# A change to a kernel

A Trainium2 kernel in raw Bass. Each change is traced through the code before it is run; then its result is given, and at the end why.

## The inputs

From the reference program:

~~~python
kernel_name = 'mk_cond_resid_d2_seqx_r2_8d4c5d'
~~~

The reference program's inputs, by name, type and shape:

~~~text
x: float32 [8, 1024, 512]
itok_BxS_0_999: int32 [8, 1024]
itok_BxS_0_4: int32 [8, 1024]
cond_512: float32 [8, 256]
cond_64: float32 [8, 64]
fside_Bx32_0: float32 [8, 32]
mask_BxS_ik0: int32 [8, 1024]
L0_cond_pw_g: float32 [500, 512]
L0_cond_pw_b: float32 [500, 512]
L0_cond_cp_g: float32 [5, 512]
L0_cond_cp_b: float32 [5, 512]
L0_cond_tm_g: float32 [5, 512]
L0_cond_tm_b: float32 [5, 512]
L0_cond_ms_g: float32 [3, 512]
L0_cond_ms_b: float32 [3, 512]
L0_cond_mem_W1: float32 [256, 512]
L0_cond_mem_b1: float32 [512]
L0_cond_mem_W2: float32 [512, 512]
L0_cond_mem_b2: float32 [512]
L0_cond_mem_g: float32 [512]
L0_cond_mem_be: float32 [512]
L0_cond_noi_W1: float32 [64, 512]
L0_cond_noi_b1: float32 [512]
L0_cond_noi_W2: float32 [512, 512]
L0_cond_noi_b2: float32 [512]
L0_cond_noi_g: float32 [512]
L0_cond_noi_be: float32 [512]
L0_cond_res_W1: float32 [32, 512]
L0_cond_res_b1: float32 [512]
L0_cond_res_W2: float32 [512, 512]
L0_cond_res_b2: float32 [512]
L0_cond_res_g: float32 [512]
L0_cond_res_be: float32 [512]
L0_cond_int_W1: float32 [3072, 512]
L0_cond_int_b1: float32 [512]
L0_cond_int_W2: float32 [512, 512]
L0_cond_int_b2: float32 [512]
L0_cond_int_g: float32 [512]
L0_cond_int_be: float32 [512]
L0_cond_aw: float32 [6]
L1_cond_weight: float32 [512, 512]
L1_cond_bias: float32 [512]
L1_cond_affine_w: float32 [512, 256]
L1_cond_affine_b: float32 [512]
~~~

## The kernel

This version passes the check below. Parts that the changes do not touch are left out, as marked.

~~~python
from contextlib import ExitStack
import concourse.bass as bass
from concourse import mybir
F32 = mybir.dt.float32
F32R = mybir.dt.float32r
I32 = mybir.dt.int32
ALU = mybir.AluOpType
ACT = mybir.ActivationFunctionType
AX = mybir.AxisListType
P = 128
D = 512
C = D // P
BATCH, SEQ = 8, 1024
TOKENS = BATCH * SEQ
TILES = TOKENS // P
GROUP = 512
TPG = GROUP // P
GROUPS = TOKENS // GROUP
KINDS, SCALES = 5, 3
QUAD = 32
TROWS = 3 * QUAD
EPS = 1e-5
DEMOD_EPS = 1e-8
CLAMP = 256.0
GAIN = 1.0 / 16.0
MAGIC = 1597463007.0
# ... lines 27 to 45 stand in the diff
def build(nc, x, x_turned, sel, idx_pw, idx_k, pw_table, cp_table, mlp_x, mem_w1, noi_w1, res_w1, mlp_w2, mlp_rows, row_src,
          tab_src, int_w1, int_w2, cols_in, b2_row, aw, weight_t, affine_t, eye, sel_cmp, out):
    with ExitStack() as ctx:
        def sb(name, shape, dt=F32):
            return ctx.enter_context(nc.sbuf_tensor(name, shape, dt))
        def sem(name):
            return ctx.enter_context(nc.semaphore(name))
        wname = ("t", "s", "h", "x", "w2", "l1")
        rname = ("a", "b", "c")
        with ExitStack() as before:
# ... lines 56 to 58 left out
            raw_w = {n: early(f"raw_{n}", [P, C, D]) for n in wname}
            tmp = {r: early(f"tmp_{r}", [P, C, GROUP]) for r in rname}
# ... lines 61 to 64 left out
        sum_r = sb("sum_r", [P, 2, GROUP], F32R)
        hi = {r: sb(f"hi_{r}", [P, C, GROUP], F32R) for r in rname}
        xT = sb("xT", [P, 2, C, GROUP])
        xt = sb("xt", [P, 2, D])
        gb = sb("gb", [P, GBUF, 2, D])
        gc = sb("gc", [P, GCBUF, D])
        ug = sb("ug", [P, C, GROUP])
        sq0 = sb("sq0", [P, GROUP])
        root = sb("root", [P, GROUP])
        sel_in = sb("sel_in", [TROWS, GROUP], I32)
# ... lines 75 to 81 stand in the diff
        half = sb("half", [P, 1])
        cols = sb("cols", [P, 6, C])
        b2c = sb("b2c", [P, 2, C])
        style = sb("style", [P, C, BATCH])
        dcoef = sb("dcoef", [P, C, BATCH])
# ... lines 87 to 93 stand in the diff
        mva = sb("mva", [P, 2, 2])
        vea = sb("vea", [P, 2, 1])
        ra = sb("ra", [P, 2, 1])
        soft = sb("soft", [P, 4, 6])
        wsm = soft[:, 3, :]
        ssum = sb("ssum", [P, C])
        bmv = sb("bmv", [P, 2])
        crow = sb("crow", [P, 4])
        w1_in, m_in = raw_w["x"], (early_hi["w2"], raw_w["w2"], early_hi["x"])
        stage_hi, stage_lo = early_hi["l1"], raw_w["l1"]
        row_raw = stage_hi[:, 0, 0:3 * C * QUAD]
# ... lines 105 to 114 left out
        row_hi = sum_r[:, 0, 0:3 * C * QUAD].rearrange("p (n c r) -> p n c r", n=3, c=C)
        row_lo = sum_r[:, 1, 0:3 * C * QUAD].rearrange("p (n c r) -> p n c r", n=3, c=C)
        brow = sq12[0:QUAD, 0, :]
        sq = (sq0[:], sq12[:, 0, :], sq12[:, 1, :], sq12[:, 0, :])
        pre = ctx.enter_context(nc.psum_tensor("pre", [P, C, GROUP], F32))
        uy = ctx.enter_context(nc.psum_tensor("uy", [P, 2, GROUP], F32))
        turn = ctx.enter_context(nc.psum_tensor("turn", [P, 2, GROUP], F32))
        ld = {n: sem(f"ld_{n}") for n in (
# ... lines 123 to 127 left out
        gb_loaded = [sem(f"gb_loaded_{u}") for u in range(GBUF)]
        gc_loaded = [sem(f"gc_loaded_{u}") for u in range(GCBUF)]
        out_stored = [sem(f"out_stored_{c}") for c in range(C)]
        aw_max, aw_exp, aw_ready = sem("aw_max"), sem("aw_exp"), sem("aw_ready")
        half_set, stat_set, vmat_set, vmat_ready = sem("half_set"), sem("stat_set"), sem("vmat_set"), sem("vmat_ready")
        tab_hi, tab_ready = {n: sem(f"tab_hi_{n}") for n in "ts"}, {n: sem(f"tab_ready_{n}") for n in "tsb"}
        row_hi_done, row_lo_done = sem("row_hi_done"), sem("row_lo_done")
        hi_done, lo_done = {n: sem(f"hi_done_{n}") for n in wname}, {n: sem(f"lo_done_{n}") for n in wname}
        mlp1_mm, mlp1_add, mlp_act, mlp_hT = sem("mlp1_mm"), sem("mlp1_add"), sem("mlp_act"), sem("mlp_hT")
        mlp2_mm, c_var, c_rs, c_ready, cT_ready = sem("mlp2_mm"), sem("c_var"), sem("c_rs"), sem("c_ready"), sem("cT_ready")
        table_mm, batch_mm = sem("table_mm"), {n: sem(f"batch_mm_{n}") for n in "rmn"}
        batch_copied, bias_ready = sem("batch_copied"), sem("bias_ready")
        style_ready, style_sq, l1_sq, dco_in, dco_ready = (
            sem(n) for n in ("style_ready", "style_sq", "l1_sq", "dco_in", "dco_ready"))
        wm_scaled, wn_added, wx_sum, w2_mean, b2_ready = (
# ... lines 143 to 154 stand in the diff
        x_hi, x_lo, xbe_done, pre_ready = sem("x_hi"), sem("x_lo"), sem("xbe_done"), sem("pre_ready")
        hid_raw, hid_hi, hid_lo = sem("hid_raw"), sem("hid_hi"), sem("hid_lo")
        u_ready, sq_done, y_ready = sem("u_ready"), sem("sq_done"), sem("y_ready")
        xq_done, x1_raw, x1_hi, x1_lo = sem("xq_done"), sem("x1_raw"), sem("x1_hi"), sem("x1_lo")
        clipped, y_done = sem("clipped"), sem("y_done")
        turn_filled, uy_read = sem("turn_filled"), sem("uy_read")
        uses = bank_uses()
        use_of = {u: k for k, u in enumerate(uses)}
# ... lines 163 to 165 left out
        def filled(eng, *use):
            eng.wait_ge(turn_filled, use_of[use] + 1)
            return turn[:, use_of[use] % 2, :]
        def last_read(use):
            k = use[0]
            if k in ("gt", "gs"):
                return (t_raw if k == "gt" else s_raw), use[1] * C + use[2] + 1
# ... lines 173 to 179 stand in the diff
            return x_stage[t] if t in x_stage else xt[:, t % 2, :]
        def xt_arrived(eng, t):
            if t in x_stage:
                eng.wait_ge(ld[f"x{t}"], 16)
# ... lines 184 to 190 left out
        def _(sp):
            def put(name, place, source):
                sp.dma_start(place, source).then_inc(ld[name], 16)
# ... lines 194 to 290 left out
        def _(pool):
# ... lines 292 to 304 left out
            def rstd_x(t):
                if t >= 4:
                    pool.wait_ge(a_done, t - 3)
                pool.wait_ge(x_var, t + 1)
                nc.gpsimd.tensor_tensor(stat[:, t % 4, 0:1], vex[:, t % 4, :], half[:], ALU.pow).then_inc(x_rstd, 1)
# ... lines 310 to 326 left out
            for i in range(GROUPS):
                f = (i + 1) * TPG
                more = i + 1 < GROUPS
# ... lines 330 to 338 left out
                if not i:
                    pool.wait_ge(c_var, 1)
                    nc.gpsimd.tensor_tensor(crow[0:TROWS, 3:4], crow[0:TROWS, 2:3], half[0:TROWS, :], ALU.pow).then_inc(c_rs, 1)
                    rstd_x(f)
                if more:
                    gather_gb(f + 2)
                    rstd_x(f + 1)
                    rstd_a(f)
                    gather_gc(f + 1)
# ... lines 348 to 355 stand in the diff
                nc.scalar.activation(w_hi[n][:], source, ACT.Copy, scale=scale).then_inc(hi_done[n], 1)
            def gate(t):
                act.wait_ge(q_done, t + 1)
                act.wait_ge(a_rstd, t + 1)
                nc.scalar.activation(gb[:, t % GBUF, 1, :], gb[:, t % GBUF, 0, :], ACT.Copy, scale=ra[:, t % 2, :]).then_inc(gate_done, 1)
            def split_t(i, c):
                act.wait_ge(t_raw, i * C + c + 1)
                nc.scalar.activation(hi["a"][:, c, :], tmp["a"][:, c, :], ACT.Copy).then_inc(t_hi, 1)
            def split_s(i, c):
                act.wait_ge(s_raw, i * C + c + 1)
                nc.scalar.activation(hi["b"][:, c, :], tmp["b"][:, c, :], ACT.Copy).then_inc(s_hi, 1)
            def split_h(i, j):
                bank = filled(act, "h", i, j)
                after(act, u_ready, i * C)
                nc.scalar.activation(hi["c"][:, :, j * P:(j + 1) * P], bank.rearrange("p (c t) -> p c t", c=C), ACT.Copy).then_inc(h_hi, 1)
# ... lines 371 to 378 left out
            def hidden(i, o):
                act.wait_ge(pre_ready, i * C + o + 1)
                act.wait_ge(h_used, i * C + o + 1)
                nc.scalar.activation(tmp["c"][:, o, :], pre[:, o, :], ACT.Silu, bias=biasc[:, o, i // 2:i // 2 + 1]).then_inc(hid_raw, 1)
                act.wait_ge(hid_raw, i * C + o + 1)
                nc.scalar.activation(hi["c"][:, o, :], tmp["c"][:, o, :], ACT.Copy).then_inc(hid_hi, 1)
            def u_out(i, o):
                act.wait_ge(u_ready, i * C + o + 1)
                if o < 3:
                    after(act, root_ready, i)
                else:
                    act.wait_ge(sq_added, 3 * i + 1)
                nc.scalar.activation(sq[o], uy[:, o % 2, :], ACT.Square, bias=b2c[:, 0, o:o + 1]).then_inc(sq_done, 1)
                after(act, y_done, (i - 1) * C + o + 1)
                nc.scalar.activation(ug[:, o, :], uy[:, o % 2, :], ACT.Identity, bias=b2c[:, 1, o:o + 1],
                                     scale=cols[:, COL_G, o:o + 1]).then_inc(uy_read, 1)
# ... lines 395 to 400 stand in the diff
            def split_x1(i, c):
                act.wait_ge(x1_raw, i * C + c + 1)
                act.wait_ge(t_used, min(i + 1, GROUPS - 1) * C + c + 1)
                nc.scalar.activation(hi["a"][:, c, :], xT[:, i % 2, c, :], ACT.Copy, scale=style[:, c, i // 2:i // 2 + 1]).then_inc(x1_hi, 1)
# ... lines 405 to 407 left out
                nc.scalar.activation(ug[:, o, :], uy[:, o % 2, :], ACT.Identity, bias=cols[:, COL_BIAS, o:o + 1],
                                     scale=dcoef[:, o, i // 2:i // 2 + 1]).then_inc(uy_read, 1)
# ... lines 410 to 416 stand in the diff
            split_rows(0)
# ... lines 418 to 450 stand in the diff
                    for c in range(C):
                        split_x1(i - 1, c)
                for c in range(C):
                    split_x(i, c)
                if not i:
                    act.wait_ge(ld["w_m"], 16)
                    nc.scalar.activation(wsum[:], wm_in, ACT.Copy, scale=wsm[:, 2:3]).then_inc(wm_scaled, 1)
# ... lines 458 to 461 left out
                    nc.scalar.activation(mh[0:QUAD, :], uy[0:QUAD, 0, :], ACT.Copy).then_inc(batch_copied, 1)
                    act.wait_ge(w2_mean, 1)
                    for c in range(C):
                        nc.scalar.activation(w_hi["w2"][:, c, :], raw_w["w2"][:, c, :], ACT.Identity, bias=ssum[:, c:c + 1]).then_inc(hi_done["w2"], 1)
                    act.wait_ge(ld["w_l1"], 16)
                    nc.scalar.activation(squares, raw_w["l1"], ACT.Square).then_inc(l1_sq, 1)
# ... lines 468 to 470 left out
                if more:
                    gate(n * TPG)
                if i:
                    y_out(i - 1, 2)
                if more:
                    gate(n * TPG + 1)
                if i:
                    y_out(i - 1, 3)
                if more:
# ... lines 480 to 508 stand in the diff
                y_out(i, o)
        @block.vector
        def _(dve):
# ... lines 512 to 516 left out
            def low(n, scale):
                dve.wait_ge(hi_done[n], 1)
                nc.vector.scalar_tensor_tensor(out=w_lo[n][:].rearrange(flat), in0=raw_w[n].rearrange(flat), scalar=scale,
                                               in1=w_hi[n][:].bitcast(F32).rearrange(flat), op0=ALU.mult, op1=ALU.subtract).then_inc(lo_done[n], 1)
            def x_moment(t):
                xt_arrived(dve, t)
                nc.vector.bn_stats(raw6[:, 0, :], xt_tile(t)).then_inc(x_stats, 1)
                dve.wait_ge(x_stats, t + 1)
                nc.vector.bn_aggr(mvx[:, t % 4, :], raw6[:, 0, :]).then_inc(x_moments, 1)
                dve.wait_ge(x_moments, t + 1)
                nc.vector.tensor_scalar(vex[:, t % 4, :], mvx[:, t % 4, 1:2], EPS, None, ALU.add).then_inc(x_var, 1)
            def expand_stat(t):
                dve.wait_ge(x_rstd, t + 1)
# ... lines 530 to 543 stand in the diff
                g, b = gb[:, t % GBUF, 0, :], gb[:, t % GBUF, 1, :]
                nc.vector.scalar_tensor_tensor(out=g, in0=xt_tile(t), scalar=mvx[:, t % 4, 0:1], in1=g,
                                               op0=ALU.subtract, op1=ALU.mult).then_inc(a1_done, 1)
                dve.wait_ge(a1_done, t + 1)
                nc.vector.scalar_tensor_tensor(out=g, in0=g, scalar=stat[:, t % 4, 0:1], in1=b,
                                               op0=ALU.mult, op1=ALU.add).then_inc(a_done, 1)
                dve.wait_ge(a_done, t + 1)
# ... lines 551 to 556 left out
            def second_norm(t):
                dve.wait_ge(gc_loaded[t % GCBUF], 16 * (t // GCBUF + 1))
                g = gb[:, t % GBUF, 0, :]
                nc.vector.scalar_tensor_tensor(out=g, in0=g, scalar=mva[:, t % 2, 0:1], in1=gc[:, t % GCBUF, :],
                                               op0=ALU.subtract, op1=ALU.mult).then_inc(q_done, 1)
            def pick_rows(i):
                bank = filled(dve, "rows", i)
                dve.wait_ge(sel_loaded, 16 * (i + 1))
                nc.vector.scalar_tensor_tensor(out=sel_in[:].bitcast(F32), in0=sel_in[:], scalar=cmp[:, 0:1], in1=bank[0:TROWS, :],
                                               op0=ALU.is_equal, op1=ALU.mult).then_inc(v_done, 1)
# ... lines 567 to 570 left out
            def make_t(i, c):
                bank = filled(dve, "gt", i, c)
                xT_arrived(dve, i, c)
                if i == 0:
                    dve.wait_ge(vmat_ready, 1)
                elif i == 1:
                    dve.wait_ge(t_used, C)
                else:
                    dve.wait_ge(y_ready, (i - 1) * C)
                nc.vector.tensor_tensor(tmp["a"][:, c, :], bank, xT[:, i % 2, c, :], ALU.mult).then_inc(t_raw, 1)
            def low_t(i, c):
                dve.wait_ge(t_hi, i * C + c + 1)
                nc.vector.tensor_tensor(lo["a"][:, c, :], tmp["a"][:, c, :], hi["a"][:, c, :].bitcast(F32), ALU.subtract).then_inc(t_lo, 1)
            def make_s(i, c):
                bank = filled(dve, "gs", i, c)
                xT_arrived(dve, i, c)
                after(dve, pre_ready, i * C)
                nc.vector.tensor_tensor(tmp["b"][:, c, :], bank, xT[:, i % 2, c, :], ALU.mult).then_inc(s_raw, 1)
            def low_s(i, c):
                dve.wait_ge(s_hi, i * C + c + 1)
                nc.vector.tensor_tensor(lo["b"][:, c, :], tmp["b"][:, c, :], hi["b"][:, c, :].bitcast(F32), ALU.subtract).then_inc(s_lo, 1)
            def low_h(i, j):
                bank = filled(dve, "h", i, j)
                dve.wait_ge(h_hi, i * TPG + j + 1)
                tok = slice(j * P, (j + 1) * P)
                nc.vector.tensor_tensor(lo["c"][:, :, tok], bank.rearrange("p (c t) -> p c t", c=C), hi["c"][:, :, tok].bitcast(F32),
                                        ALU.subtract).then_inc(h_lo, 1)
# ... lines 598 to 600 left out
            def low_hid(i, o):
                dve.wait_ge(hid_hi, i * C + o + 1)
                nc.vector.tensor_tensor(lo["c"][:, o, :], tmp["c"][:, o, :], hi["c"][:, o, :].bitcast(F32), ALU.subtract).then_inc(hid_lo, 1)
            def add_square(i, k):
                dve.wait_ge(sq_done, i * C + k + 1)
                after(dve, sq_added, 3 * i + k - 1)
                if k < 3:
                    nc.vector.tensor_tensor(sq0[:], sq0[:], sq[k], ALU.add).then_inc(sq_added, 1)
                else:
                    nc.vector.scalar_tensor_tensor(out=sq0[:], in0=sq[k], scalar=C * EPS, in1=sq0[:],
                                                   op0=ALU.add, op1=ALU.add).then_inc(sq_added, 1)
            def low_sum(i):
                dve.wait_ge(sum_hi, i + 1)
                nc.vector.tensor_tensor(sum_r[:, 1, :], sq0[:], sum_r[:, 0, :].bitcast(F32), ALU.subtract).then_inc(sum_lo, 1)
            def inverse_root(v, y, h, chain, done):
                chain(nc.vector.tensor_scalar(y.bitcast(I32), v.bitcast(I32), -0.5, MAGIC, ALU.mult, ALU.add))
                chain(nc.vector.tensor_tensor(h, y, y, ALU.mult))
                chain(nc.vector.tensor_tensor(h, v, h, ALU.mult))
                chain(nc.vector.scalar_tensor_tensor(out=h, in0=h, scalar=-10.0 / 3.0, in1=h, op0=ALU.add, op1=ALU.mult))
                chain(nc.vector.scalar_tensor_tensor(out=y, in0=h, scalar=5.0, in1=y, op0=ALU.add, op1=ALU.mult))
                chain(nc.vector.tensor_tensor(h, y, y, ALU.mult))
                chain(nc.vector.scalar_tensor_tensor(out=h, in0=h, scalar=-27.0 / 1024.0, in1=v, op0=ALU.mult, op1=ALU.mult))
                nc.vector.scalar_tensor_tensor(out=y, in0=h, scalar=9.0 / 16.0, in1=y, op0=ALU.add, op1=ALU.mult).then_inc(done, 1)
            root_steps = [0]
            def find_root(i):
                def chain(ins):
# ... lines 627 to 633 stand in the diff
                nc.vector.tensor_tensor(ug[:, c, :], ug[:, c, :], root[:], ALU.mult).then_inc(xq_done, 1)
                dve.wait_ge(xq_done, i * C + c + 1)
                dve.wait_ge(xbe_done, i * C + c + 1)
                nc.vector.tensor_tensor(xT[:, i % 2, c, :], ug[:, c, :], xT[:, i % 2, c, :], ALU.add).then_inc(x1_raw, 1)
            def low_x1(i, c):
                dve.wait_ge(x1_hi, i * C + c + 1)
                nc.vector.scalar_tensor_tensor(out=lo["a"][:, c, :], in0=xT[:, i % 2, c, :], scalar=style[:, c, i // 2:i // 2 + 1],
                                               in1=hi["a"][:, c, :].bitcast(F32), op0=ALU.mult, op1=ALU.subtract).then_inc(x1_lo, 1)
# ... lines 642 to 650 left out
            def finish(i, o):
                dve.wait_ge(uy_read, 8 * i + C + o + 1)
# ... lines 653 to 659 stand in the diff
            dve.wait_ge(ld["aw"], 16)
            link(nc.vector.tensor_reduce(soft[:, 2, 1:2], soft[:, 0, :], AX.X, ALU.max))
            nc.vector.tensor_scalar(soft[:, 2, 0:1], soft[:, 2, 1:2], -1.0, None, ALU.mult).then_inc(aw_max, 1)
            x_moment(1)
            expand_stat(0)
            x_moment(2)
            expand_stat(1)
            x_moment(3)
# ... lines 668 to 670 left out
            nc.vector.tensor_scalar(wsm, soft[:, 1, :], soft[:, 2, 3:4], None, ALU.mult).then_inc(aw_ready, 1)
# ... lines 672 to 674 left out
            for n in "ts":
                dve.wait_ge(tab_hi[n], 1)
                q = slice(QUAD, 2 * QUAD)
                nc.vector.tensor_tensor(tab[n][q, :], tab_raw[n][q, :], tab[n][q, :].bitcast(F32), ALU.subtract).then_inc(tab_ready[n], 1)
            dve.wait_ge(ld["cmp"], 16)
            pick_rows(0)
            low_rows(0)
            first_norm(0)
            second_norm(0)
            make_t(0, 0)
            make_t(0, 1)
            low("t", wsm[:, 1:2])
# ... lines 687 to 724 stand in the diff
                    dve.wait_ge(ld["mrows"], 16)
                    nc.vector.tensor_tensor(mh, uy[0:TROWS, 0, :], mrows[:, 0, :], ALU.add).then_inc(mlp1_add, 1)
                first_norm(f - 1)
                low_h(i, 2)
                if not i:
                    bank = filled(dve, "mlp_h")
                    nc.vector.tensor_copy(mhT.rearrange("p c r -> p (c r)"), bank[:, 0:C * TROWS]).then_inc(mlp_hT, 1)
                second_norm(f - 1)
                low_h(i, 3)
                if not i:
                    bank = filled(dve, "styles")
                    dve.wait_ge(ld["cols"], 16)
# ... lines 737 to 750 left out
                if not i:
# ... lines 752 to 761 left out
                    for m in range(3):
                        quad = slice(QUAD * m, QUAD * (m + 1))
                        src = bank[:, 0:C * TROWS].rearrange("p (c r) -> p c r", c=C)[:, :, quad]
# ... lines 765 to 781 left out
                    nc.vector.tensor_tensor(biasc[:], bank[:, 0:C * QUAD].rearrange("p (c r) -> p c r", c=C)[:, :, 0:BATCH],
                                            cols[:, COL_B1, :].unsqueeze(2).to_broadcast([P, C, BATCH]), ALU.add).then_inc(bias_ready, 1)
                    dve.wait_ge(ld["w_w2"], 16)
                    link(nc.vector.tensor_reduce(ssum[:], raw_w["w2"], AX.X, ALU.add))
                    nc.vector.tensor_scalar(ssum[:], ssum[:], -1.0 / D, None, ALU.mult).then_inc(w2_mean, 1)
                    for c in range(C):
                        dve.wait_ge(hi_done["w2"], c + 1)
                        nc.vector.scalar_tensor_tensor(out=w_lo["w2"][:, c, :], in0=raw_w["w2"][:, c, :], scalar=ssum[:, c:c + 1],
                                                       in1=w_hi["w2"][:, c, :].bitcast(F32), op0=ALU.add, op1=ALU.subtract).then_inc(lo_done["w2"], 1)
                    x_moment(f)
# ... lines 792 to 803 stand in the diff
                if more:
                    second_norm(f + 1)
                    x_moment(f + 2)
# ... lines 807 to 843 stand in the diff
                                            ALU.add).then_inc(dco_in, 1)
                    dve.wait_ge(dco_in, 1)
                    inverse_root(small[:, 1], dcoef[:], small[:, 0], link, dco_ready)
                    low("l1", 1.0)
            i = GROUPS - 1
            add_square(i, 3)
            low_sum(i)
# ... lines 851 to 855 left out
        def _(pe):
            place = [0]
            def fill(*use):
                k = place[0]
                assert uses[k] == use, (uses[k], use)
                place[0] += 1
                if k >= 2:
                    pe.wait_ge(*last_read(uses[k - 2]))
                return turn[:, k % 2, :]
            def transposes(bank, src, rows_in, width):
# ... lines 866 to 880 stand in the diff
                if i == 0:
                    pe.wait_ge(tab_ready[which], 1)
                pe.matmul(bank, tab[which][:, c * P:(c + 1) * P], rows[:], start=True, stop=True).then_inc(turn_filled, 1)
            def turn_h(i, j):
                bank = fill("h", i, j)
                t = i * TPG + j
                pe.wait_ge(gate_done, t + 1)
                transposes(bank, gb[:, t % GBUF, 1, :], P, P)
# ... lines 889 to 896 stand in the diff
                pe.wait_ge(hi_sem, hi_n)
                for o in range(C):
# ... lines 899 to 906 left out
                for o in range(C):
                    last = pe.matmul(pre[:, o, :], w_hi[n][:, c, o * P:(o + 1) * P], lo[ring][:, c, :], start=False, stop=False)
                last.then_inc(used, 1)
# ... lines 910 to 915 left out
            def offsets(i):
                for o in range(C):
                    last = pe.matmul(pre[:, o, :], tab["b"][:, o * P:(o + 1) * P], rows[:], start=False, stop=False)
                last.then_inc(b_used, 1)
            def unit_x(i, o):
                if i == 0 and o == 0:
                    pe.wait_ge(lo_done["x"], 1)
                cut = slice(o * P, (o + 1) * P)
                for c in range(C):
                    pe.wait_ge(x_lo, i * C + c + 1)
                    pe.matmul(pre[:, o, :], w_hi["x"][:, c, cut], hi["b"][:, c, :], start=False, stop=False)
                    pe.matmul(pre[:, o, :], w_lo["x"][:, c, cut], hi["b"][:, c, :], start=False, stop=False)
                    last = pe.matmul(pre[:, o, :], w_hi["x"][:, c, cut], lo["b"][:, c, :], start=False, stop=c == C - 1)
                last.then_inc(pre_ready, 1)
# ... lines 930 to 935 left out
            def unit_u(i, o):
                if i == 0 and o == 0:
                    pe.wait_ge(lo_done["w2"], C)
                cut = slice(o * P, (o + 1) * P)
                bank = uy_bank(8 * i + o)
                for c in range(C):
                    pe.wait_ge(hid_hi, i * C + c + 1)
                    pe.matmul(bank, w_hi["w2"][:, c, cut], hi["c"][:, c, :], start=c == 0, stop=False)
                    pe.matmul(bank, w_lo["w2"][:, c, cut], hi["c"][:, c, :], start=False, stop=False)
                    pe.wait_ge(hid_lo, i * C + c + 1)
                    last = pe.matmul(bank, w_hi["w2"][:, c, cut], lo["c"][:, c, :], start=False, stop=c == C - 1)
                last.then_inc(u_ready, 1)
            def unit_y(i, o):
# ... lines 949 to 952 left out
                for c in range(C):
# ... lines 954 to 957 left out
                    last = pe.matmul(bank, w_hi["l1"][:, c, cut], lo["a"][:, c, :], start=False, stop=c == C - 1)
                last.then_inc(y_ready, 1)
            def mlp_first():
                pe.wait_ge(ld["mx"], 16)
                pe.wait_ge(ld["w1"], 48)
                for m, chunks, k in ((2, (3,), 32), (1, (2,), 64), (0, (0, 1), P)):
                    for c in chunks:
                        last = pe.matmul(uy[QUAD * m:QUAD * (m + 1), 0, :], mx[0:k, c, :], w1_in[0:k, c, :],
                                         start=c == chunks[0], stop=c == chunks[-1])
                last.then_inc(mlp1_mm, 1)
            def mlp_second():
                pe.wait_ge(mlp_hT, 1)
                for m in range(3):
                    pe.wait_ge(ld[f"m{m}"], 16)
                    quad = slice(QUAD * m, QUAD * (m + 1))
                    for c in range(C):
                        last = pe.matmul(uy[quad, 0, :], mhT[:, c, quad], m_in[m][:, c, :], start=c == 0, stop=c == C - 1)
                    last.then_inc(mlp2_mm, 1)
            def style_cols():
                bank = fill("styles")
                pe.wait_ge(ld["aff"], 16)
                for o in range(C):
                    for k in range(2):
                        last = pe.matmul(bank[:, o * BATCH:(o + 1) * BATCH], aff_raw[:, k, o * P:(o + 1) * P], mx[:, k, 0:BATCH],
                                         start=k == 0, stop=k == 1)
                last.then_inc(turn_filled, 1)
            def offset_table():
                pe.wait_ge(row_lo_done, 1)
                names = "tsh"
                for k, n in enumerate(names):
                    for c in range(C):
                        pe.matmul(uy[0:QUAD, 1, :], row_hi[:, k, c, :], w_hi[n][:, c, :], start=k == 0 and c == 0, stop=False)
                        pe.matmul(uy[0:QUAD, 1, :], row_hi[:, k, c, :], w_lo[n][:, c, :], start=False, stop=False)
                        last = pe.matmul(uy[0:QUAD, 1, :], row_lo[:, k, c, :], w_hi[n][:, c, :], start=False,
                                         stop=k == 2 and c == C - 1)
                last.then_inc(table_mm, 1)
            def batch_rows():
                pe.wait_ge(cT_ready, 3)
                for n, m, w in (("r", 2, wr_in), ("m", 0, wm_in), ("n", 1, wn_in)):
                    pe.wait_ge(ld[f"w_{n}"], 16)
                    for c in range(C):
                        last = pe.matmul(uy[0:QUAD, 0, :], mhT[:, c, QUAD * m:QUAD * (m + 1)], w[:, c, :],
                                         start=n == "r" and c == 0, stop=n == "n" and c == C - 1)
                    last.then_inc(batch_mm[n], 1)
# ... lines 1002 to 1004 left out
            def demod():
                bank = fill("dcoef")
                pe.wait_ge(l1_sq, 1)
                pe.wait_ge(style_sq, 1)
                for o in range(C):
                    for c in range(C):
                        last = pe.matmul(bank[:, o * BATCH:(o + 1) * BATCH], squares[:, c, o * P:(o + 1) * P], small[:, 0, c, :],
                                         start=c == 0, stop=c == C - 1)
# ... lines 1013 to 1037 stand in the diff
                if not i:
                    bank = fill("mlp_h")
                    pe.wait_ge(mlp_act, 1)
                    transposes(bank, mh, TROWS, TROWS)
                turn_h(i, 3)
# ... lines 1043 to 1050 left out
                if not i:
                    bank = fill("mlp_c")
                    pe.wait_ge(c_ready, 1)
                    transposes(bank, mh, TROWS, TROWS)
                    offset_table()
# ... lines 1056 to 1078 stand in the diff
            for o in range(C):
                unit_y(GROUPS - 1, o)
def kernel(**inputs):
# ... lines 1082 to 1114 left out
        for k, row in enumerate(("b1", "b2", "g", "be")):
# ... lines 1116 to 1143 left out
~~~

## The check

Each version is built for the chip and then run in the instruction-level simulator with its race detector on. The run must end, and the outputs must be finite and agree with the reference within bounds. A version can fail by a data race, a semaphore race, a deadlock, NaN or inf, wrong values, a read of memory that it has not written, or a refusal by the build. The simulator fills memory that was never written with NaN and refuses most reads of bytes that still belong to an earlier tile.

## Change 1, to the kernel above

~~~diff
--- before.py
+++ after.py
@@ -27,19 +27,19 @@
 COL_G, COL_BE, COL_B2, COL_BIAS, COL_AFFB, COL_B1 = range(6)
 GBUF, GCBUF = 3, 1
 def bank_uses():
-    uses = [("rows", 0)] + [("gt", 0, c) for c in range(C)] + [("gs", 0, 0), ("gs", 0, 1)]
+    uses = [("rows", 0)] + [("gt", 0, c) for c in range(3)]
     for i in range(GROUPS):
-        uses += [("gs", i, 2), ("h", i, 0)]
+        uses += [("gt", i, 3), ("gs", i, 0), ("gs", i, 1), ("h", i, 0)]
         if i:
             uses += [("var", i - 1)]
-        uses += [("gs", i, 3), ("h", i, 1), ("h", i, 2)]
+        uses += [("gs", i, 2), ("h", i, 1), ("gs", i, 3), ("h", i, 2)]
         if not i:
             uses += [("mlp_h",)]
         uses += [("h", i, 3)]
         if not i:
             uses += [("styles",), ("mlp_c",), ("batch",)]
         if i + 1 < GROUPS:
-            uses += [("rows", i + 1)] + [("gt", i + 1, c) for c in range(C)] + [("gs", i + 1, 0), ("gs", i + 1, 1)]
+            uses += [("rows", i + 1)] + [("gt", i + 1, c) for c in range(3)]
         if not i:
             uses += [("dcoef",)]
     return uses + [("var", GROUPS - 1)]
@@ -75,7 +75,7 @@
         rows = sb("rows", [TROWS, GROUP], F32R)
         tab = {n: sb(f"tab_{n}", [TROWS, D], F32R) for n in "tsb"}
         ident = sb("ident", [P, P])
-        vmat = sb("vmat", [P, P], F32R)
+        vmat = sb("vmat", [P, 2], F32R)
         cmp = sb("cmp", [TROWS, 1])
         pw_ids = sb("pw_ids", [P, TILES], I32)
         k_ids = sb("k_ids", [P, TILES], I32)
@@ -87,7 +87,7 @@
         biasc = sb("biasc", [P, C, BATCH])
         small = sb("small", [P, 2, C, BATCH])
         stat = sb("stat", [P, 4, 4])
-        expand = sb("expand", [P, 2, 3, 4, 8])
+        expand = sb("expand", [P, 4, 3, 4, 8])
         raw6 = sb("raw6", [P, 3, 6])
         mvx = sb("mvx", [P, 4, 2])
         vex = sb("vex", [P, 4, 1])
@@ -143,12 +143,12 @@
             sem(n) for n in ("wm_scaled", "wn_added", "wx_sum", "w2_mean", "b2_ready"))
         step = sem("step")
         x_stats, x_moments, x_var, x_rstd, x_shift = (sem(n) for n in ("x_stats", "x_moments", "x_var", "x_rstd", "x_shift"))
-        e_ready, e_used, a1_done, a_done = sem("e_ready"), sem("e_used"), sem("a1_done"), sem("a_done")
+        e_ready, a1_done, a_done = sem("e_ready"), sem("a1_done"), sem("a_done")
         a_stats, a_moments, a_var, a_rstd = sem("a_stats"), sem("a_moments"), sem("a_var"), sem("a_rstd")
         q_done, gate_done, h_hi, h_lo = sem("q_done"), sem("gate_done"), sem("h_hi"), sem("h_lo")
         v_done, rows_hi, rows_ready, b_used = sem("v_done"), sem("rows_hi"), sem("rows_ready"), sem("b_used")
-        sq_added, sum_hi, sum_lo, root_step, root_ready = (
-            sem(n) for n in ("sq_added", "sum_hi", "sum_lo", "root_step", "root_ready"))
+        sq_added, sum_hi, sum_lo, var_read, root_step, root_ready = (
+            sem(n) for n in ("sq_added", "sum_hi", "sum_lo", "var_read", "root_step", "root_ready"))
         t_raw, t_hi, t_lo, t_used = sem("t_raw"), sem("t_hi"), sem("t_lo"), sem("t_used")
         s_raw, s_hi, s_lo, s_used = sem("s_raw"), sem("s_hi"), sem("s_lo"), sem("s_used")
         h_used = sem("h_used")
@@ -173,7 +173,7 @@
             if k == "h":
                 return h_lo, use[1] * TPG + use[2] + 1
             if k in ("var", "rows"):
-                return (root_ready if k == "var" else v_done), use[1] + 1
+                return (var_read if k == "var" else v_done), use[1] + 1
             return {"mlp_h": (mlp_hT, 1), "styles": (style_ready, 1), "mlp_c": (cT_ready, 3), "batch": (bias_ready, 1),
                     "dcoef": (dco_in, 1)}[k]
         def xt_tile(t):
@@ -348,8 +348,8 @@
                     rstd_a(f + 1)
                     gather_gc(f + 2)
                     rstd_x(f + 2)
+                    rstd_x(f + 3)
                     rstd_a(f + 2)
-                    rstd_x(f + 3)
         @block.scalar
         def _(act):
             def high(n, source, scale):
@@ -395,6 +395,9 @@
             def split_sum(i):
                 act.wait_ge(sq_added, 3 * i + 3)
                 nc.scalar.activation(sum_r[:, 0, :], sq0[:], ACT.Copy).then_inc(sum_hi, 1)
+            def read_var(i):
+                bank = filled(act, "var", i)
+                nc.scalar.activation(sq[2], bank, ACT.Copy).then_inc(var_read, 1)
             def add_be(i, c):
                 act.wait_ge(x_lo, i * C + c + 1)
                 nc.scalar.activation(xT[:, i % 2, c, :], xT[:, i % 2, c, :], ACT.Identity, bias=cols[:, COL_BE, c:c + 1]).then_inc(xbe_done, 1)
@@ -410,7 +413,7 @@
             act.wait_ge(aw_max, 1)
             nc.scalar.activation(soft[:, 1, :], soft[:, 0, :], ACT.Exp, bias=soft[:, 2, 0:1]).then_inc(aw_exp, 1)
             act.wait_ge(vmat_set, 1)
-            nc.scalar.activation(vmat[:], tmp["a"][:, 0, 0:P], ACT.Copy).then_inc(vmat_ready, 1)
+            nc.scalar.activation(vmat[:], tmp["a"][:, 0, 0:2], ACT.Copy).then_inc(vmat_ready, 1)
             for n in "ts":
                 act.wait_ge(ld[f"tab_{n}"], 16)
                 nc.scalar.activation(tab[n][:], tab_raw[n], ACT.Copy).then_inc(tab_hi[n], 1)
@@ -418,33 +421,40 @@
             act.wait_ge(aw_ready, 1)
             act.wait_ge(ld["w_t"], 16)
             high("t", raw_w["t"], wsm[:, 1:2])
-            for c in range(C):
-                split_t(0, c)
+            split_t(0, 0)
+            split_t(0, 1)
             gate(0)
-            act.wait_ge(ld["w_s"], 16)
-            high("s", raw_w["s"], wsm[:, 5:6])
-            split_s(0, 0)
             gate(1)
-            act.wait_ge(ld["row"], 16)
-            nc.scalar.activation(row_hi, row_raw.rearrange("p (n c r) -> p n c r", n=3, c=C), ACT.Copy).then_inc(row_hi_done, 1)
-            gate(2)
-            act.wait_ge(ld["w_h"], 16)
-            high("h", raw_w["h"], wsm[:, 0:1])
             for i in range(GROUPS):
                 n, more = i + 1, i + 1 < GROUPS
                 if i:
                     u_out(i - 1, 3)
+                split_t(i, 2)
+                if i:
+                    split_sum(i - 1)
+                split_t(i, 3)
+                if not i:
+                    act.wait_ge(ld["w_s"], 16)
+                    high("s", raw_w["s"], wsm[:, 5:6])
+                split_s(i, 0)
                 split_s(i, 1)
+                split_h(i, 0)
+                if i:
+                    read_var(i - 1)
+                else:
+                    act.wait_ge(ld["row"], 16)
+                    nc.scalar.activation(row_hi, row_raw.rearrange("p (n c r) -> p n c r", n=3, c=C), ACT.Copy).then_inc(row_hi_done, 1)
                 split_s(i, 2)
-                split_h(i, 0)
-                if i:
-                    split_sum(i - 1)
+                if not i:
+                    gate(2)
+                split_h(i, 1)
                 split_s(i, 3)
-                split_h(i, 1)
-                if not i:
+                split_h(i, 2)
+                if not i:
+                    act.wait_ge(ld["w_h"], 16)
+                    high("h", raw_w["h"], wsm[:, 0:1])
                     act.wait_ge(mlp1_add, 1)
                     nc.scalar.activation(mh, mh, ACT.Silu).then_inc(mlp_act, 1)
-                split_h(i, 2)
                 gate(i * TPG + 3)
                 split_h(i, 3)
                 if i:
@@ -480,29 +490,30 @@
                     gate(n * TPG + 2)
                 if not i:
                     act.wait_ge(bias_ready, 1)
-                hidden(i, 0)
-                hidden(i, 1)
+                for o in range(C):
+                    hidden(i, o)
                 if more:
                     split_rows(n)
-                hidden(i, 2)
-                hidden(i, 3)
                 if not i:
                     act.wait_ge(b2_ready, 1)
-                for o in range(3):
-                    if more:
-                        split_t(n, o)
-                    u_out(i, o)
-                    add_be(i, o)
+                u_out(i, 0)
+                if more:
+                    split_t(n, 0)
+                u_out(i, 1)
+                add_be(i, 0)
+                if more:
+                    split_t(n, 1)
+                add_be(i, 1)
+                u_out(i, 2)
+                add_be(i, 2)
                 add_be(i, 3)
-                if more:
-                    split_t(n, 3)
-                    split_s(n, 0)
                 if not i:
                     filled(act, "dcoef")
                     high("l1", raw_w["l1"], 1.0)
             i = GROUPS - 1
             u_out(i, 3)
             split_sum(i)
+            read_var(i)
             for c in range(C):
                 split_x1(i, c)
             for o in range(C):
@@ -530,14 +541,10 @@
                 nc.vector.scalar_tensor_tensor(out=stat[:, t % 4, 1:2], in0=mvx[:, t % 4, 0:1], scalar=-1.0, in1=stat[:, t % 4, 0:1],
                                                op0=ALU.mult, op1=ALU.mult).then_inc(x_shift, 1)
                 dve.wait_ge(x_shift, t + 1)
-                if t >= 2:
-                    b, j = (t - 2) // TPG, (t - 2) % TPG
-                    if j < TPG - 1:
-                        dve.wait_ge(e_used, b * (TPG - 1) + j + 1)
-                    else:
-                        dve.wait_ge(turn_filled, use_of["rows", b] + 1)
+                if t >= TPG:
+                    dve.wait_ge(turn_filled, use_of["rows", t // TPG - 1] + 1)
                 src = stat[:, t % 4, :].unsqueeze(1).unsqueeze(3).to_broadcast([P, 3, 4, 8])
-                nc.vector.tensor_copy(expand[:, t % 2], src).then_inc(e_ready, 1)
+                nc.vector.tensor_copy(expand[:, t % 4], src).then_inc(e_ready, 1)
             def first_norm(t):
                 dve.wait_ge(x_rstd, t + 1)
                 dve.wait_ge(gb_loaded[t % GBUF], 16 * (t // GBUF + 1))
@@ -627,7 +634,8 @@
                     root_steps[0] += 1
                     ins.then_inc(root_step, 1)
                     dve.wait_ge(root_step, root_steps[0])
-                inverse_root(filled(dve, "var", i), root[:], sq0[:], chain, root_ready)
+                dve.wait_ge(var_read, i + 1)
+                inverse_root(sq[2], root[:], sq0[:], chain, root_ready)
             def make_x1(i, c):
                 dve.wait_ge(uy_read, 8 * i + c + 1)
                 dve.wait_ge(root_ready, i + 1)
@@ -653,7 +661,7 @@
                 nc.vector.tensor_scalar(ug[:, o, :], ug[:, o, :], CLAMP, -CLAMP, ALU.min, ALU.max).then_inc(clipped, 1)
                 dve.wait_ge(clipped, i * C + o + 1)
                 nc.vector.tensor_tensor(xT[:, i % 2, o, :], ug[:, o, :], xT[:, i % 2, o, :], ALU.add).then_inc(y_done, 1)
-            nc.vector.memset(tmp["a"][:, 0, 0:P], 1.0 / D).then_inc(vmat_set, 1)
+            nc.vector.memset(tmp["a"][:, 0, 0:2], 1.0 / D).then_inc(vmat_set, 1)
             link(nc.vector.memset(stat[:, :, 2:3], 1.0))
             link(nc.vector.memset(stat[:, :, 3:4], 0.0))
             x_moment(0)
@@ -687,38 +695,40 @@
             low_t(0, 0)
             make_t(0, 2)
             low_t(0, 1)
-            make_t(0, 3)
-            low_t(0, 2)
-            make_s(0, 0)
-            low_t(0, 3)
-            make_s(0, 1)
             first_norm(1)
             second_norm(1)
-            low("s", wsm[:, 5:6])
-            low_s(0, 0)
-            first_norm(2)
-            dve.wait_ge(row_hi_done, 1)
-            nc.vector.tensor_tensor(row_lo, row_raw.rearrange("p (n c r) -> p n c r", n=3, c=C), row_hi.bitcast(F32),
-                                    ALU.subtract).then_inc(row_lo_done, 1)
-            second_norm(2)
             for i in range(GROUPS):
                 n, more = i + 1, i + 1 < GROUPS
                 f = n * TPG
+                low_t(i, 2)
+                if i:
+                    add_square(i - 1, 3)
+                make_t(i, 3)
+                make_s(i, 0)
+                if i:
+                    low_sum(i - 1)
+                low_t(i, 3)
+                if not i:
+                    low("s", wsm[:, 5:6])
+                low_s(i, 0)
+                make_s(i, 1)
+                low_h(i, 0)
+                low_s(i, 1)
                 make_s(i, 2)
-                if i:
-                    add_square(i - 1, 3)
-                low_s(i, 1)
-                low_h(i, 0)
-                if i:
-                    low_sum(i - 1)
-                low_s(i, 2)
                 if i and more:
                     x_moment(f)
                 if i:
                     find_root(i - 1)
+                else:
+                    first_norm(2)
+                    dve.wait_ge(row_hi_done, 1)
+                    nc.vector.tensor_tensor(row_lo, row_raw.rearrange("p (n c r) -> p n c r", n=3, c=C), row_hi.bitcast(F32),
+                                            ALU.subtract).then_inc(row_lo_done, 1)
+                    second_norm(2)
+                low_h(i, 1)
                 make_s(i, 3)
+                low_s(i, 2)
                 low_s(i, 3)
-                low_h(i, 1)
                 if not i:
                     low("h", wsm[:, 0:1])
                     dve.wait_ge(mlp1_mm, 1)
@@ -792,12 +802,12 @@
                 if more:
                     x_moment(f + 1)
                     expand_stat(f)
+                    expand_stat(f + 1)
                     first_norm(f)
                 if i:
                     finish(i - 1, 0)
                 if more:
                     second_norm(f)
-                    expand_stat(f + 1)
                     first_norm(f + 1)
                 if i:
                     finish(i - 1, 1)
@@ -807,37 +817,31 @@
                 if i:
                     finish(i - 1, 2)
                 if more:
+                    x_moment(f + 3)
                     expand_stat(f + 2)
                     first_norm(f + 2)
-                    x_moment(f + 3)
+                    expand_stat(f + 3)
                 if i:
                     finish(i - 1, 3)
                 if more:
                     second_norm(f + 2)
-                    expand_stat(f + 3)
-                    pick_rows(n)
                 low_hid(i, 0)
                 low_hid(i, 1)
+                low_hid(i, 2)
+                if more:
+                    pick_rows(n)
+                low_hid(i, 3)
                 if more:
                     low_rows(n)
-                low_hid(i, 2)
-                low_hid(i, 3)
-                if more:
                     make_t(n, 0)
-                    make_t(n, 1)
                     low_t(n, 0)
                 add_square(i, 1)
                 if more:
+                    make_t(n, 1)
                     low_t(n, 1)
+                add_square(i, 2)
+                if more:
                     make_t(n, 2)
-                    make_t(n, 3)
-                add_square(i, 2)
-                if more:
-                    low_t(n, 2)
-                    make_s(n, 0)
-                    low_t(n, 3)
-                    make_s(n, 1)
-                    low_s(n, 0)
                 if not i:
                     bank = filled(dve, "dcoef")
                     nc.vector.tensor_scalar(small[:, 1], bank[:, 0:C * BATCH].rearrange("p (c b) -> p c b", c=C), DEMOD_EPS, None,
@@ -866,15 +870,13 @@
                 for c in range(C):
                     last = pe.transpose(bank[:, c * width:c * width + rows_in], src[:, c * P:(c + 1) * P], ident[0:rows_in, 0:rows_in])
                 last.then_inc(turn_filled, 1)
-            def rows_in(i, js=range(TPG)):
-                for j in js:
-                    if j == 0:
-                        rows_bank[0] = fill("rows", i)
+            def rows_in(i):
+                bank = fill("rows", i)
+                for j in range(TPG):
                     pe.wait_ge(e_ready, i * TPG + j + 1)
-                    last = pe.transpose(rows_bank[0][0:TROWS, j * P:(j + 1) * P],
-                                        expand[:, j % 2].rearrange("p q s k -> p (q s k)"), ident[:])
-                    last.then_inc(e_used if j < TPG - 1 else turn_filled, 1)
-            rows_bank = [None]
+                    src = expand[:, j].rearrange("p q s k -> p (q s k)")
+                    last = pe.transpose(bank[0:TROWS, j * P:(j + 1) * P], src, ident[:])
+                last.then_inc(turn_filled, 1)
             def gain(which, i, c):
                 bank = fill("g" + which, i, c)
                 pe.wait_ge(rows_ready, i + 1)
@@ -889,8 +891,8 @@
             def variance(i):
                 bank = fill("var", i)
                 pe.wait_ge(sum_lo, i + 1)
-                pe.matmul(bank, vmat[:], sum_r[:, 0, :], start=True, stop=False)
-                pe.matmul(bank, vmat[:], sum_r[:, 1, :], start=False, stop=True).then_inc(turn_filled, 1)
+                pe.matmul(bank, vmat[:, 0:1].to_broadcast([P, P]), sum_r[:, 0, :], start=True, stop=False)
+                pe.matmul(bank, vmat[:, 0:1].to_broadcast([P, P]), sum_r[:, 1, :], start=False, stop=True).then_inc(turn_filled, 1)
             def by_chunk(n, i, c, ring, hi_sem, hi_n, lo_sem, lo_n, used, first=False):
                 if i == 0 and c == 0:
                     pe.wait_ge(hi_done[n], 1)
@@ -1013,25 +1015,26 @@
                 last.then_inc(turn_filled, 1)
             pe.wait_ge(ld["ident"], 16)
             rows_in(0)
-            for c in range(C):
+            for c in range(3):
                 gain("t", 0, c)
-            gain("s", 0, 0)
-            gain("s", 0, 1)
             for i in range(GROUPS):
                 n, more = i + 1, i + 1 < GROUPS
                 unit_t(i, 0)
-                gain("s", i, 2)
+                gain("t", i, 3)
+                gain("s", i, 0)
                 unit_t(i, 1)
+                gain("s", i, 1)
                 turn_h(i, 0)
                 unit_t(i, 2)
                 if i:
                     variance(i - 1)
+                gain("s", i, 2)
                 unit_t(i, 3)
-                gain("s", i, 3)
+                turn_h(i, 1)
                 if not i:
                     mlp_first()
                 unit_s(i, 0)
-                turn_h(i, 1)
+                gain("s", i, 3)
                 unit_s(i, 1)
                 turn_h(i, 2)
                 unit_s(i, 2)
@@ -1056,23 +1059,17 @@
                     batch_rows()
                     pe.wait_ge(tab_ready["b"], 1)
                     offsets(0)
-                    for o in range(C):
-                        unit_x(i, o)
-                    rows_in(n)
                 else:
                     for o in range(C):
                         unit_y(i - 1, o)
-                        if more:
-                            rows_in(n, (o,))
-                    for o in range(C):
-                        unit_x(i, o)
                 for o in range(C):
-                    if more:
+                    unit_x(i, o)
+                if more:
+                    rows_in(n)
+                for o in range(C):
+                    unit_u(i, o)
+                    if more and o < 3:
                         gain("t", n, o)
-                    unit_u(i, o)
-                if more:
-                    gain("s", n, 0)
-                    gain("s", n, 1)
                 if not i:
                     demod()
             variance(GROUPS - 1)
~~~

### Trace

1. The hunks, in order.
- `bank_uses`: new order of the two `turn` banks.
- `vmat`: [P, P] to [P, 2]. `expand`: 2 slots to 4.
- Semaphores: `e_used` goes, `var_read` comes. `last_read` of "var" becomes `var_read`.
- Pool: `rstd_x(f + 3)` moves before `rstd_a(f + 2)`.
- ScalarE: new `read_var` copies the variance bank to `sq[2]`; the `vmat` copy shrinks; splits, gates and `add_be` are reordered.
- VectorE: `expand_stat` has a new wait and slot; `find_root` reads `sq[2]`; the memset shrinks; the main order changes.
- TensorE: `rows_in` is whole again, `variance` takes a broadcast stationary operand, and gains and turns are reordered.

2. Does PE's fill order match `uses`? The prologue fills rows 0, gt 0,0 to gt 0,2. An iteration fills gt3, gs0, gs1, h0, var(i-1), gs2, h1, gs3, h2, [mlp_h], h3, [styles, mlp_c, batch], rows n, gt n,0 to n,2, [dcoef]; the last is var(GROUPS-1). The list has the same sequence. The place of the "styles" call and the batch fill is left out, but that part is unchanged. `assert uses[k] == use` holds on what is printed.

3. Can the bank waits close a cycle in a middle trip, i = 5? A fill waits for the last read two places back.
- gt3 and gs0 wait for `t_raw` 22 and 23, made at the end of trip 4.
- gs1 waits for make_t(5,3). VectorE first does low_t(5,2) (needs split_t 2, after u_out(4,3)) and add_square(4,3). Both need only PE's finished `unit_u(4,3)`.
- var waits for make_s(5,1) and `sum_lo` 5. VectorE reaches low_sum(4) after add_square(4,3), and ScalarE does split_sum(4) after split_t(5,2).
- gs2 waits for low_h(5,0), whose split_h follows split_s(5,1), fed by make_s(5,1).
- h1 waits for `var_read` 5, and `read_var(4)` follows split_h(5,0).
- find_root(4) follows make_s(5,2), whose gs2 was filled after var. gs3 waits for gs2, h2 for h1, and low_h(5,1) precedes make_s(5,3). h3 waits for gs3.
All edges point backward in the orders.

4. End of the trip. PE: unit_x, rows_in(n), then unit_u. VectorE: low_hid 0 to 2, pick_rows(n), low_hid 3. `unit_u` needs `hid_lo` of all chunks, hence pick_rows, hence rows_in, which stands before unit_u. `rows_in` needs `e_ready` 4n+4, and expand_stat(f+3) stands before the low_hid calls. split_rows(n) follows all `hidden` calls, so low_hid(i,3) has its `hid_hi`. gain t(n,0) follows unit_u 0 and needs `rows_ready`, from low_rows after low_hid 3. low_t(n,0) gets split_t after u_out(i,0), and add_square(i,1) gets u_out(i,1) next. No cycle.

5. First trip, i = 0. VectorE's low("s") waits for `hi_done["s"]`; ScalarE issues it after split_t(0,3), fed by make_t(0,3), which is earlier on VectorE. `row_hi_done` is waited for after make_s(0,2); ScalarE writes `row_hi` after split_h(0,0), before split_s(0,2). gate(2) needs `q_done` 3, from second_norm(2), before low_h(0,1), whose split_h comes after gate(2). high("h") stands before the wait for `mlp1_add`, which VectorE raises after low("h"). gate(1) needs second_norm(1), which stands before the loop. Closed. dcoef: gs(1,0) waits for `dco_in`, raised after make_t(1,2).

6. `sq[2]` is `sq12[:, 1, :]`. Does `read_var(i-1)` overwrite squares still unread? It waits for the variance matmul, which waits `sum_lo`, after `sq_added` 3(i-1)+3, so add_square(i-1,2) is complete. Does u_out(i,2) overwrite before find_root(i-1) has read? `after(act, root_ready, i)` holds it back. find_root waits `var_read` i. Its `h` is `sq0`, already read by split_sum and low_sum; u_out(i,0) waits `root_ready` too. The operands are 4-byte, and ScalarE may read PSUM, so they are legal.

7. `expand`: expand_stat(t), t >= 4, waits `turn_filled` for rows t//4-1. For t = 4 that is use 0 + 1 = 1; rows_in increments once after its fourth transpose, and the Trainium skill's TensorE page says matmuls complete in program order. All four slots are therefore read. Tiles 0 to 3 have fresh slots. The wait for t = f is on the previous group's rows, long finished.

8. Pool against VectorE. expand_stat(f+1) now precedes first_norm(f) and needs rstd_x(f+1). Pool reaches it after gather_gb(f+2), before rstd_a(f), with `a_done` f-2 and `x_var` f+2; x_moment(f+1) comes first. For tile f+3: Pool does gather_gc(f+2) (needs second_norm(f+1)), rstd_x(f+2), rstd_x(f+3) (needs `a_done` f and x_moment(f+3)), rstd_a(f+2). VectorE does x_moment(f+3), expand_stat(f+2), first_norm(f+2), expand_stat(f+3). No cycle. `stat` slot 3 was last read by first_norm(f-1), inside `a_done` f. `xt` slot of f+3 held f+1, read by first_norm(f+1) already. The load's own wait on the SP queue is left out.

9. `hi["a"]`: split_t(i,3), moved into trip i, stands before split_x1(i-1), which waits `t_used` i*C+c+1. Its own `t_raw` implies `y_ready` (i-1)*C, so unit_y(i-2) is done. For i = 1, `t_used` C protects it. make_s waits `pre_ready` i*C, so `hi["b"]` is free; split_h waits `u_ready` i*C. `sum_r` holding row_hi/row_lo is rewritten by split_sum(0) and low_sum(0) only after u_out, behind offset_table on PE.

10. `vmat`: both columns receive 1/D, and column 0 is read with step 0 over 128 columns. Each stationary column equals the old one, so the sum is unchanged. The Trainium skill states no rule against a zero step on that operand, and its fast-load column-step range includes 0; the builder's own rule is not printed. `make_t(0, c)` still waits `vmat_ready` before reusing `tmp["a"]`.

11. Space: `expand` grows 768 bytes, `vmat` shrinks 504, a net 264 bytes per partition. The allocations of several buffers are left out, so no total can be formed.

12. No printed access is unordered and no cycle appears. The riskiest new access is `read_var` writing `sq[2]` between two uses as a square buffer; `after(act, root_ready, i)` and `dve.wait_ge(var_read, i + 1)` close it. What remains is the zero-step stationary operand, the 264 bytes and the unseen SP waits. The forecast is a pass.

Verdict before the run: it passes the check (chance of passing: 80 in 100).

### Result

The version passed the check. It also gave the right result on a Trainium2 chip.

## Why change 1 passed

A near version deadlocked:

~~~text
DeadlockException: Deadlock detected!
simulate(): machine quiescent with 37 timeline(s) still parked — deadlock:
  core 0 I-15273: parked on SemWait { wait: SyncWait { sync_type: semaphore, id: 244, ant_name: Some("x1_hi"), wait_mode: sem_ge_imm, wait_value: Some(61), wait_reg: None }, receive_overhead_ns: 29 }
  core 0 I-15369: parked on SemWait { wait: SyncWait { sync_type: semaphore, id: 96, ant_name: Some("barrier_Pool_Activation_PE_DVE_SP_gather"), wait_mode: sem_ge_imm, wait_value: Some(4), wait_reg: None }, receive_overhead_ns: 8 }
[cut]
~~~

From that version to this one:

~~~diff
--- before.py
+++ after.py
@@ -514,4 +514,5 @@
             u_out(i, 3)
             split_sum(i)
+            read_var(i)
             for c in range(C):
                 split_x1(i, c)
~~~

The place that could most easily break is the last group's variance. `find_root` no longer reads the bank that `variance` filled; it waits `dve.wait_ge(var_read, i + 1)` and reads `sq[2]`, so every `find_root(i)` needs a `read_var(i)` on ScalarE. The loop only issues `read_var(i - 1)`, which covers groups up to `GROUPS - 2`. The line `read_var(i)` after the loop, between `split_sum(i)` and the `split_x1` calls, covers the last group.

GROUPS is 8192 / 512 = 16. Without that line `var_read` stops at 15, while the last `find_root` waits for 16. VectorE parks there, so the last `make_x1` and `low_x1` do not run and ScalarE has nothing to split.

The near version differs only by that line. Its message shows a wait on `x1_hi` for 61 = 15 * 4 + 0 + 1, the first chunk of the last group. ScalarE raises that count in `split_x1`, which waits for `x1_raw`, which `make_x1` raises after `root_ready`. The printed part of the message does not show the `var_read` wait; that VectorE is parked on it is the likely reading, from the code. The rule comes from the code: a wait on a semaphore that is raised by 1 each time, as `var_read` is, needs as many increments as its value.

The trace in hindsight. The forecast was right. Steps 3 to 5 decided it by following the new waits on both sides. Steps 6 and 12 name the right risk, the hand-over through `sq[2]`, and step 12 cites `dve.wait_ge(var_read, i + 1)`, but neither counts `var_read` for the last group; the line after the loop makes it 16.

Step 9 holds: for i >= 2 `make_t` waits for `y_ready` (i-1)*C, for i = 1 for `t_used` C, and trip 0 has no earlier group in `hi["a"]` to protect.

The build and the chip run settle the zero-step stationary operand and the 264 bytes of step 11. Step 8 left the SP queue's waits open, as they are not printed; the run ended cleanly. Step 2 rested on the left-out "styles" and batch places.

To carry over. When a change puts a new copy and a new semaphore between a producer and its reader in a software-pipelined loop, count the increments against the waits for the last group, whose work stands after the loop.
